# A change to a kernel

A Trainium2 kernel in raw Bass for eight cores. Each change is traced through the code before it is run; then its result is given, and at the end why.

## The inputs

From the reference program:

~~~python
kernel_name = 'mk_conv_seq_d4_conv_nchw512_r2_236206'
~~~

The reference program's inputs, by name, type and shape, before any split over the cores:

~~~text
x: float32 [8, 256, 32, 32]
L0_conv_gn_w: float32 [256]
L0_conv_gn_b: float32 [256]
L0_conv_wq: float32 [256, 256]
L0_conv_bq: float32 [256]
L0_conv_wk: float32 [256, 256]
L0_conv_bk: float32 [256]
L0_conv_wv: float32 [256, 256]
L0_conv_bv: float32 [256]
L0_conv_wp: float32 [256, 256]
L0_conv_bp: float32 [256]
L1_conv_gn_gamma: float32 [256]
L1_conv_gn_beta: float32 [256]
L1_conv_wq: float32 [256, 256]
L1_conv_bq: float32 [256]
L1_conv_wk: float32 [256, 256]
L1_conv_bk: float32 [256]
L1_conv_wv: float32 [256, 256]
L1_conv_bv: float32 [256]
L1_conv_wp: float32 [256, 256]
L1_conv_bp: float32 [256]
L2_conv_Wq: float32 [32, 256]
L2_conv_bq: float32 [32]
L2_conv_Wk: float32 [32, 256]
L2_conv_bk: float32 [32]
L2_conv_Wv: float32 [256, 256]
L2_conv_bv: float32 [256]
L2_conv_gamma: float32 [1]
L3_conv_w_proj: float32 [256, 768]
L3_conv_b_proj: float32 [768]
L3_conv_w_out: float32 [256, 256]
L3_conv_b_out: float32 [256]
~~~

## The kernel

This version passes the check below. Parts that the changes do not touch are left out, as marked.

~~~python
from contextlib import ExitStack
import concourse.bass as bass
from concourse import mybir
F32 = mybir.dt.float32
F32R = mybir.dt.float32r
ALU = mybir.AluOpType
ACT = mybir.ActivationFunctionType
AX_X = mybir.AxisListType.X
CORES = 8
P = 128
C = 256
CT = C // P
N = 1024
NT = N // P
CH = 512
NCH = N // CH
TCH = CH // P
GROUPS = 32
GN_EPS = 1e-6
D = 32
H = 8
HG = P // D
NG = H // HG
ST = 3 * D
SCALE_C = float(C) ** -0.5
SCALE_D = float(D) ** -0.5
DMA = 16
VW = C + 2
BLK = NG * NCH
STEPS3 = BLK * NT
RING3 = 3
PB3 = 5
PAIRS = HG * TCH
SINGLES = NCH * PAIRS
STEP_MAX = SINGLES // NT
LEAD = 4
MAX_FIRST = 4
PV_BANK, DEN_BANK, MAX_BANK = 3, 4, 5
MAX_BANKS = 3
SUM_AT = 4
DIVIDE_AT = 3
DIVIDE_PARTS = 4
ROWS_AT = 4
PROJ_AT = 7
STACKS = [("q", 0, (0,)), ("k", 0, (0,)), ("k", 0, (1,)), ("q", 0, (1,)), ("k", 1, (0, 1)), ("q", 1, (0, 1))]
POOL_STACK = 3
POOL_HEADS = 2
LAG = (2, 2, 3)
EARLY2 = {5: ((0, range(0, 3)),), 6: ((0, range(3, 6)),), 7: ((0, range(6, 8)), (1, range(0, 8)))}
SMALL = {}
for _l in range(2):
    for _name in ("gn_w", "gn_b", "bq", "bk", "bv", "bp"):
        SMALL[_l, _name] = (len(SMALL) * CT, CT)
_at = len(SMALL) * CT
for _key, _width in (((2, "bv"), CT), ((2, "gamma"), 1), ((2, "bq"), 1), ((2, "bk"), 1), ((3, "b"), 3 * NG), ((3, "b_out"), CT)):
    SMALL[_key] = (_at, _width)
    _at += _width
NS = _at
def build(nc, x, consts, small_dram, w_gn, w2, w3, out):
    ctx = ExitStack()
    with ctx:
        def sb(name, shape, dt=F32):
            return ctx.enter_context(nc.sbuf_tensor(name, shape, dt))
        def sem(name):
            return ctx.enter_context(nc.semaphore(name))
        def sems(name, n):
            return [sem(f"{name}{i}") for i in range(n)]
        banks = ctx.enter_context(nc.psum_tensor("banks", [P, 8, CH], F32))
# ... lines 69 to 73 left out
        PB = 3
# ... lines 75 to 99 left out
        def col(l, name):
            at, width = SMALL[l, name]
            return small[:, at:at + width]
# ... lines 103 to 116 left out
        probs3 = [h.rearrange("p t n -> p (t n)"), probs[:, 0:2, :].rearrange("p b n -> p (b n)"), raw23[:, 0:HG * CH],
                  sb("probs3a", [P, HG * CH]), sb("probs3b", [P, HG * CH])]
        probs3 = [b.rearrange("p (h n) -> p h n", h=HG) for b in probs3]
# ... lines 120 to 132 left out
        u_bias_done, o_bias_made, o_bias_done = (sems(n, 2) for n in ("u_bias_done", "o_bias_made", "o_bias_done"))
        out_b_made, out_b_done = sem("out_b_made"), sem("out_b_done")
        gamma_done, ob2_done = sem("gamma_done"), sem("ob2_done")
        w2_hi, w2_lo, w3_hi, w3_lo = sem("w2_hi"), sem("w2_lo"), sem("w3_hi"), sem("w3_lo")
        chain = sem("chain")
        stats_made = sem("stats_made")
        mv_made, gmean_made, gvar_in, gvar_made, ve_made, rstd_made, norm_made = (
            sems(n, 2) for n in ("mv_made", "gmean_made", "gvar_in", "gvar_made", "ve_made", "rstd_made", "norm_made"))
        h_made = sems("h_made", 2)
        hi_done, lo_done = sems("hi_done", 4), sems("lo_done", 4)
        u_made, u_hi_done, u_lo_done = sems("u_made", 3), sems("u_hi_done", 3), sems("u_lo_done", 3)
        v_made, v_hi_done, v_lo_done, t_made = sems("v_made", 3), sems("v_hi_done", 3), sems("v_lo_done", 3), sems("t_made", 2)
        s_made, bias_set, exp_done, rden_done, p_done = (sems(n, 3) for n in ("s_made", "bias_set", "exp_done", "rden_done", "p_done"))
        turn_made, turned_hi, turned_lo = sems("turn_made", 3), sems("turned_hi", 3), sems("turned_lo", 3)
        acc_made, x_new = sems("acc_made", 3), sems("x_new", 3)
        unit_made, unit_hi, unit_full, unit_lo = sem("unit_made"), sem("unit_hi"), sem("unit_full"), sem("unit_lo")
        stacked, pool_stacked, ones_placed = sems("stacked", len(STACKS)), sem("pool_stacked"), sem("ones_placed")
        first_made, first_done = sem("first_made"), sem("first_done")
        max3_made, max3_done, head_max_made, rows_made, rows_done = (sem(n) for n in ("max3_made", "max3_done", "head_max_made", "rows_made", "rows_done"))
        rows_placed = sems("rows_placed", BLK)
        ring3_full, ring3_free, pv3_made, pv3_copied = sem("ring3_full"), sem("ring3_free"), sem("pv3_made"), sem("pv3_copied")
        sum3_done, sum3_used, den3_made = sem("sum3_done"), sem("sum3_used"), sem("den3_made")
        inverted, heads_div, proj_made, out_done, stored = (sem(n) for n in ("inverted", "heads_div", "proj_made", "out_done", "stored"))
        def tile(t):
            return slice(t * P, (t + 1) * P)
        def chunk(ch):
            return slice(ch * CH, (ch + 1) * CH)
        def pair(first):
            return banks[:, first:first + 2, :].rearrange("p a n -> p (a n)")
        def value_banks(j2):
            return 4 + 2 * (j2 % 2)
        def turned_half(part, it, half):
            return turned[:, it // TCH, part, half * TCH:(half + 1) * TCH, tile(it % TCH)]
        def turn_bank(half):
            return banks[:, 4 + half, :].rearrange("p (j n) -> p j n", n=P)
        def halves_turned(it, half):
            return NCH * it + half + 1
        VW_BANK = 4
        BIAS_BANK, BIAS = 6, 8
        FILLER_BANK, FILLERS = 3, (26, 3)
        O_BIAS_BANK = 7
        UNITS = [("q", 0, 0), ("k", 0, 0), ("v", 0, 0), ("v", 0, 1), ("k", 0, 1), ("q", 0, 1),
                 ("q", 1, 0), ("k", 1, 0), ("v", 0, 2), ("v", 0, 3), ("k", 1, 1), ("q", 1, 1)]
        UNIT_BANKS = (0, 1, 6, 7)
        BESIDE = 2
        LATE = 1
        FIRST_BANK = 2
        START3 = [("unit", 2), ("unit", 3), ("unit", 4), ("unit", 5), ("first", 0), ("unit", 6), ("first", 1), ("unit", 7), ("first", 2),
                  ("unit", 8), ("first", 3), ("unit", 9), ("unit", 10)]
        def unit_bank(n):
            return banks[:, UNIT_BANKS[n % len(UNIT_BANKS)], :]
        def qk_before(n):
            return sum(kind != "v" for kind, _, _ in UNITS[:n])
        def unit_whole(k):
            return probs3[PB3 - 1][:, k % HG, :]
        def stack_of(kind, g, ch):
            n = [k == kind and of == g and ch in chunks for k, of, chunks in STACKS].index(True)
            return stacked[n], 3 * DMA * (HG - POOL_HEADS if n == POOL_STACK else HG)
        def unit_index(kind, g, ch):
            return UNITS.index((kind, g, ch))
        RING = []
# ... lines 194 to 197 left out
        def ring(*use):
            n = RING.index(use)
            return n, banks[:, RING_BANK[n], :]
        def ring_before(use):
            return max((n + 1 for n in range(use) if RING_BANK[n] == RING_BANK[use]), default=0)
        def maxima_before(s):
            return min(MAX_FIRST + (STEP_MAX + 2) * s, STEP_MAX * (s + LEAD), (BLK - 1) * SINGLES)
        def maxima_by(s):
            return range(maxima_before(s), maxima_before(s + 1))
        WIDE_FROM = min(s for s in range(STEPS3) if maxima_before(s) == (BLK - 1) * SINGLES) + 1
        four_from = RING.index(("score", WIDE_FROM, 0))
        RING_BANK = [n % RING3 if n < four_from else (MAX_BANK, 0, 1, 2)[(n - four_from) % 4] for n in range(len(RING))]
        def max_bank(c):
            return banks[:, MAX_BANK + c % MAX_BANKS, :]
        def row_bank(n):
            return (ring("rows", n, 0)[1] if n else banks[:, PV_BANK, :])[0:PAIRS, 0:P]
        def proj_bank(t):
            return banks[:, MAX_BANK + 1 + t, :]
        def rows_turned(n):
            return (ring3_full, ring("rows", n, 0)[0] + 1) if n else (rows_made, 1)
        def rows_copied(n):
            return (ring3_free, ring("rows", n, 0)[0] + 1) if n else (rows_done, 1)
        def sum_pairs(s):
            return range((s - SUM_AT) // 2, (s - SUM_AT) // 2 + 1) if s >= SUM_AT and s % 2 == 0 else range(0)
        def stack(eng, n, of_group, done):
            kind, g, chunks = STACKS[n]
            part = "qk".index(kind)
            lo_row, at = (2, 1)[part], slice(chunks[0] * CH, (chunks[-1] + 1) * CH)
            eng.wait_ge(unit_lo, qk_before(unit_index(kind, g, chunks[-1]) + 1))
            for hd in of_group:
                for r in range(3):
                    src = qk3[g][part][r == lo_row][D * hd:D * (hd + 1), at]
                    dst = stacks[g][part][D * r:D * (r + 1), chunks[0]:chunks[-1] + 1, hd, :]
                    src = src.rearrange("p (c n) -> p c n", n=CH)
                    eng.dma_start(dst.bitcast(F32), src.bitcast(F32)).then_inc(done, DMA)
        block = ctx.enter_context(nc.Block())
        @block.sync
        def _(sp):
            for t in range(CT):
                sp.dma_start(xa[:, t, :], x[:, t, :]).then_inc(x_loaded[t], DMA)
            sp.dma_start(raw[:, 0, 0:2], w_gn[0][:, 0:2]).then_inc(wqk_loaded[0], DMA)
            sp.dma_start(raw[:, 0, 2:4], w_gn[0][:, 2:4]).then_inc(wvp_loaded[0], DMA)
# ... lines 240 to 246 left out
            def place_rows(n):
                sp.wait_ge(*rows_copied(n))
                dst = stacks[n // NCH][0][ST:ST + 1, n % NCH, :, :].rearrange("p h (t q) -> p (h t) q", q=P)
                sp.dma_start(dst.bitcast(F32), max_rows[n % 2].bitcast(F32)).then_inc(rows_placed[n], DMA)
# ... lines 251 to 264 left out
        def _(pe):
            mm = nc.tensor.matmul
            def mm3(dst, lhs, rhs, first, last):
                for n, (i, j) in enumerate(((0, 0), (0, 1), (1, 0))):
                    ins = mm(dst, lhs[i], rhs[j], start=first and n == 0, stop=last and n == 2)
                return ins
            def halves(both, *at):
                return [b[at] for b in both]
            full = slice(0, P)
            h_both, u_both, v_both = (h_hi, h_lo), (u_hi, u_lo), (v_hi, v_lo)
            def make_u_weights(l):
                pe.wait_ge(wqk_loaded[l], DMA)
                if l:
                    pe.wait_ge(exp_done[l - 1], NT)
                for t in range(CT):
                    for m in range(CT):
                        ins = mm(banks[:, 0, t * C:(t + 1) * C], raw[:, l, 0, m, tile(t)], raw[:, l, 1, m, :], start=m == 0, stop=m == CT - 1)
                ins.then_inc(uw_made[l], 1)
            def make_v_weights(l, t):
                if t == 0:
                    pe.wait_ge(wvp_loaded[l], DMA)
                for m in range(CT):
                    mm(banks[:, VW_BANK + t, 0:C], raw[:, l, 2, m, tile(t)], raw[:, l, 3, m, :], start=m == 0, stop=m == CT - 1)
            def make_v_weights_bias(l, t):
                for m in range(CT):
                    ins = mm(banks[:, VW_BANK + t, C:VW], raw[:, l, 0, m, tile(t)], col(l, "bk")[:, m:m + 1].to_broadcast([P, VW - C]), start=m == 0, stop=m == CT - 1)
                ins.then_inc(vw_made[l], 1)
            def make_u_bias(l):
                pe.wait_ge(bq_wide_set, l + 1)
                for t in range(CT):
                    for m in range(CT):
                        mm(banks[:, BIAS_BANK, BIAS + t:BIAS + t + 1], raw[:, l, 1, m, tile(t)], col(l, "bq")[:, m:m + 1], start=m == 0, stop=m == CT - 1)
                for m in range(CT):
                    ins = mm(banks[:, BIAS_BANK, BIAS + CT:BIAS + CT + 1], bq_wide[:, l, m, :], col(l, "bk")[:, m:m + 1], start=m == 0, stop=m == CT - 1)
                ins.then_inc(u_bias_made[l], 1)
            def make_o_bias(l):
                pe.wait_ge(v_lo_done[l], 4)
                for t in range(CT):
                    for m in range(CT):
                        ins = mm(banks[:, O_BIAS_BANK, t:t + 1], raw[:, l, 3, m, tile(t)], col(l, "bv")[:, m:m + 1], start=m == 0, stop=m == CT - 1)
                ins.then_inc(o_bias_made[l], 1)
            def make_out_bias():
                pe.wait_ge(out_w_loaded, DMA)
                pe.wait_ge(v_lo_done[2], 1)
                for t in range(CT):
                    for g in range(NG):
                        ins = mm(banks[:, VW_BANK, t:t + 1], out_w[:, g, tile(t)], col(3, "b")[:, 2 * NG + g:2 * NG + g + 1], start=g == 0, stop=g == NG - 1)
                ins.then_inc(out_b_made, 1)
            def group_mean(l):
                pe.wait_ge(mv_made[l], CT)
                mm(banks[:, 6, 0:CT], gmean, mv[:, :, 0], start=True, stop=True).then_inc(gmean_made[l], 1)
            def group_variance(l):
                pe.wait_ge(gvar_in[l], 1)
                mm(banks[:, 7, 0:CT], gmean, vv[:, :], start=True, stop=True).then_inc(gvar_made[l], 1)
# ... lines 319 to 371 left out
            def turn(l, it):
                pe.wait_ge(p_done[l], it + 1)
                for half in range(NCH):
                    if it == 0:
                        pe.wait_ge(v_lo_done[l], 3)
                    else:
                        pe.wait_ge(turned_lo[l], halves_turned(it - 1, half))
                    for j in range(TCH):
                        ins = nc.tensor.transpose(turn_bank(half)[:, j, :], probs[:, it % PB, tile(half * TCH + j)], ident)
                    ins.then_inc(turn_made[l], 1)
# ... lines 382 to 443 left out
            def keep_busy(count):
                for _ in range(count):
                    mm(banks[:, FILLER_BANK, :], filler[:, 0:P], filler, start=True, stop=True)
# ... lines 447 to 466 left out
            def convolve3(n):
                kind, g, at = UNITS[n]
                dst = unit_bank(n)
                pe.wait_ge(lo_done[3], CT * ((at if kind != "v" else at // 2) + 1))
                if n == 0:
                    pe.wait_ge(w3_lo, 3)
# ... lines 473 to 486 left out
                ins.then_inc(unit_made, 1)
            def first_maxima(half, t):
                pe.wait_ge(unit_hi, 1 + unit_index("k", 0, half))
                if half or t:
                    pe.wait_ge(first_done, NCH * (half * TCH + t))
                for hd in range(HG):
                    rows = slice(D * hd, D * (hd + 1))
                    ins = mm(banks[:, FIRST_BANK + hd, :], qk3[0][0][0][rows, tile(t)], qk3[0][1][0][rows, chunk(half)], start=True, stop=True)
                    if hd % 2:
                        ins.then_inc(first_made, 1)
            def row_max3(c):
                n, m = 1 + c // SINGLES, c % SINGLES
                hd, t, half = m // (NCH * TCH), m // NCH % TCH, m % NCH
                g, ch = n // NCH, n % NCH
                if m == 0:
                    pe.wait_ge(*stack_of("q", g, ch))
                    pe.wait_ge(pool_stacked, 3 * POOL_HEADS * DMA)
                    for key_chunk in range(NCH):
                        pe.wait_ge(*stack_of("k", g, key_chunk))
                if c == 0:
                    pe.wait_ge(first_done, 2 * NCH * TCH)
                    pe.wait_ge(unit_hi, len(UNITS))
                    pe.wait_ge(unit_full, qk_before(len(UNITS)))
                if c >= MAX_BANKS:
                    pe.wait_ge(max3_done, c - MAX_BANKS + 1)
                mm(max_bank(c), stacks[g][0][0:ST, ch, hd, tile(t)], stacks[g][1][0:ST, half, hd, :], start=True, stop=True).then_inc(max3_made, 1)
            def turn_max3(n):
                pe.wait_ge(head_max_made, n + 1)
                if n:
                    pe.wait_ge(ring3_free, ring_before(ring("rows", n, 0)[0]))
                mm(row_bank(n), head_max[:, n, :], ident, start=True, stop=True).then_inc(rows_turned(n)[0], 1)
            def score3(s, hd):
                n = s // NT
                g, ch, jt = n // NCH, n % NCH, s % NT
                if jt == 0 and hd == 0:
                    if n == 0:
                        pe.wait_ge(unit_full, qk_before(len(UNITS)))
                        pe.wait_ge(unit_hi, len(UNITS))
                        pe.wait_ge(first_done, 2 * NCH * TCH)
                        pe.wait_ge(*stack_of("q", 0, 0))
# ... lines 527 to 532 left out
                if before:
                    pe.wait_ge(ring3_free, before)
                if use == four_from:
                    pe.wait_ge(max3_done, (BLK - 1) * SINGLES)
                mm(dst, stacks[g][1][0:ST + 1, jt // TCH, hd, tile(jt % TCH)], stacks[g][0][0:ST + 1, ch, hd, :], start=True, stop=True).then_inc(ring3_full, 1)
            def weigh3(s):
                n, jt = s // NT, s % NT
                pe.wait_ge(ring3_free, ring("score", s, HG - 1)[0] + 1)
                if s == 0:
                    pe.wait_ge(rows_done, 1)
                if jt == 0 and n:
                    pe.wait_ge(pv3_copied, n)
                for hd in range(HG):
                    ins = mm(banks[D * hd:D * (hd + 1), PV_BANK, :], v3[:, jt, (n // NCH * HG + hd) * D:(n // NCH * HG + hd + 1) * D],
                             probs3[s % PB3][:, hd, :], start=jt == 0, stop=jt == NT - 1)
                ins.then_inc(pv3_made, 1)
            def add_denominators(s, first, last):
                for hd in range(HG):
                    ins = mm(banks[D * hd:D * (hd + 1), DEN_BANK, :], ones[:, :], probs3[s % PB3][:, hd, :], start=first, stop=last)
                return ins
            def denominators(k):
                n, at = k // (NT // 2), k % (NT // 2)
                pe.wait_ge(sum3_done, k + 1)
                if at == 0 and n:
                    pe.wait_ge(inverted, (DIVIDE_PARTS - 1) * (n - 1) + 1)
                ins = add_denominators(2 * k, at == 0, at == NT // 2 - 1)
                ins.then_inc(sum3_used, 1)
            def project(ch, t, groups):
                pe.wait_ge(heads_div, groups[-1] * NCH + ch + 1)
                if ch:
                    pe.wait_ge(out_done, t + 1)
                elif t == 0:
                    pe.wait_ge(max3_done, (BLK - 1) * SINGLES)
                for group in groups:
                    ins = mm(proj_bank(t), out_w[:, group, tile(t)], heads[:, group, chunk(ch)], start=group == 0, stop=group == NG - 1)
                if groups[-1] == NG - 1:
                    ins.then_inc(proj_made, 1)
            weigh(2, 1, 0, range(NT // 2))
            for n in range(BESIDE):
                convolve3(n)
            weigh(2, 1, 0, range(NT // 2, NT))
            first_maxima(0, 0)
            weigh(2, 1, 1, range(3))
            first_maxima(0, 1)
# ... lines 577 to 583 left out
                else:
                    first_maxima(1, n)
            turn_max3(0)
            for n in range(len(UNITS) - LATE, len(UNITS)):
                convolve3(n)
            for c in range(maxima_before(0)):
                row_max3(c)
            for s in range(STEPS3):
                n, jt = s // NT, s % NT
                maxima = list(maxima_by(s))
                for hd in range(HG):
                    score3(s, hd)
                    for c in maxima[hd:hd + 1]:
                        row_max3(c)
                for c in maxima[HG:]:
                    row_max3(c)
                if s:
                    weigh3(s - 1)
                for k in sum_pairs(s):
                    denominators(k)
                if jt == ROWS_AT and n + 1 < BLK:
                    turn_max3(n + 1)
                if n == BLK - 1 and jt == PROJ_AT:
                    for t in range(CT):
                        project(0, t, range(NG))
            for t in range(CT):
                project(1, t, range(1))
            denominators(STEPS3 // 2 - 2)
            add_denominators(STEPS3 - 2, False, False)
            pe.wait_ge(ring3_free, ring("score", STEPS3 - 1, HG - 1)[0] + 1)
            add_denominators(STEPS3 - 1, False, True).then_inc(den3_made, 1)
            weigh3(STEPS3 - 1)
            for t in range(CT):
                project(1, t, range(1, NG))
        @block.scalar
        def _(act):
            run = nc.scalar.activation
            act.dma_start(small[:, :], small_dram).then_inc(small_loaded, DMA)
            act.dma_start(ident_mean[:, :, :], consts).then_inc(consts_loaded, DMA)
            def split_u_weights(l):
                act.wait_ge(uw_made[l], 1)
                run(u_w[0].rearrange("p t c -> p (t c)"), banks[:, 0, :], ACT.Copy).then_inc(uw_hi_done[l], 1)
            def split_v_weights(l):
                act.wait_ge(vw_made[l], CT)
                run(v_w[0][:, :, :], banks[:, VW_BANK:VW_BANK + CT, 0:VW], ACT.Copy).then_inc(vw_hi_done[l], 1)
            def normalise(l, ch):
                act.wait_ge(norm_made[l], 1)
                for t in range(CT):
                    run(h_hi[:, t, chunk(ch)], xa[:, t, chunk(ch)], ACT.Identity, bias=gn_t[:, t:t + 1], scale=gn_s[:, t:t + 1]).then_inc(hi_done[l], 1)
            def split_input(l, ch, tiles=range(CT)):
                for t in tiles:
                    act.wait_ge(x_new[l - 1], CT * ch + t + 1)
                    run(h_hi[:, t, chunk(ch)], xa[:, t, chunk(ch)], ACT.Copy).then_inc(hi_done[l], 1)
            def split_u(l, k):
                which, ch = k % 2, k // 2
                act.wait_ge(u_made[l], k + 1)
                if l < 2:
                    if k == 0:
                        act.wait_ge(u_bias_done[l], 1)
                    run(u_hi[:, which, chunk(ch)], banks[:, k, :], ACT.Identity, bias=u_b[:, l, which:which + 1]).then_inc(u_hi_done[l], 1)
                else:
                    run((q2, k2)[which][:, chunk(ch)], banks[0:ST, k, :], ACT.Identity, bias=col(2, ("bq", "bk")[which])[0:ST, :]).then_inc(u_hi_done[l], 1)
            def split_values(l, j2):
                act.wait_ge(v_made[l], j2 + 1)
                first = value_banks(j2)
                run(v_hi[:, 2 * j2:2 * j2 + 2, :], banks[:, first:first + 2, 0:C], ACT.Copy).then_inc(v_hi_done[l], 1)
            def exps(l, it):
                act.wait_ge(bias_set[l], it + 1)
                if it >= PB:
                    act.wait_ge(turn_made[l], halves_turned(it - PB, NCH - 1))
                run(probs[:, it % PB, :], pair(2 * (it % 2)), ACT.Exp, bias=bias[:, it:it + 1], scale=SCALE_C if l < 2 else 1.0,
                    accum_out=den[:, it:it + 1]).then_inc(exp_done[l], 1)
            def split_turned(l, it):
                for half in range(NCH):
                    act.wait_ge(turn_made[l], halves_turned(it, half))
                    run(turned_half(0, it, half), turn_bank(half), ACT.Copy).then_inc(turned_hi[l], 1)
            def attend(l):
                if l < 2:
# ... lines 662 to 693 left out
            attend(0)
            act.wait_ge(w2_loaded, DMA)
            run(qk_w2[0].rearrange("p a t c -> p (a t c)"), raw_qk2, ACT.Copy).then_inc(w2_hi, 1)
            act.wait_ge(gamma_done, 1)
            run(v_w2[0].rearrange("p t c -> p (t c)"), gamma_wv, ACT.Copy).then_inc(w2_hi, 1)
            split_u_weights(1)
# ... lines 700 to 702 left out
            split_input(2, 0)
            act.wait_ge(w3_loaded, DMA)
            for part in range(3):
                run(w_qkv3[0][:, part], raw3[:, part], ACT.Copy).then_inc(w3_hi, 1)
# ... lines 707 to 709 left out
            def unit_high(n):
                kind, g, at = UNITS[n]
                act.wait_ge(unit_made, n + 1)
                if kind == "v":
                    run(v3[:, 2 * at:2 * at + 2, :].rearrange("p t c -> p (t c)"), unit_bank(n), ACT.Copy).then_inc(unit_hi, 1)
                else:
                    part = "qk".index(kind)
                    run(qk3[g][part][0][:, chunk(at)], unit_bank(n), ACT.Identity, bias=col(3, "b")[:, part * NG + g:part * NG + g + 1]).then_inc(unit_hi, 1)
            def unit_entire(n):
                kind, g, at = UNITS[n]
                if kind == "v":
                    return
                part, k = "qk".index(kind), qk_before(n)
                if k >= HG:
                    act.wait_ge(unit_lo, k - HG + 1)
                run(unit_whole(k), unit_bank(n), ACT.Identity, bias=col(3, "b")[:, part * NG + g:part * NG + g + 1]).then_inc(unit_full, 1)
            def copy_rows(n):
                act.wait_ge(*rows_turned(n))
                if n >= 2:
                    act.wait_ge(rows_placed[n - 2], DMA)
                run(max_rows[n % 2], row_bank(n), ACT.Copy, scale=-1.0).then_inc(rows_copied(n)[0], 1)
            def exp3(s):
                if s == PB3 - 1:
                    act.wait_ge(unit_lo, qk_before(len(UNITS)))
                if s >= PB3:
                    before = s - PB3
                    act.wait_ge(pv3_made, before + 1)
                    if before % 2:
                        act.wait_ge(sum3_done, before // 2 + 1)
                    else:
                        act.wait_ge(sum3_used, before // 2 + 1)
                for hd in range(HG):
                    use, src = ring("score", s, hd)
                    act.wait_ge(ring3_full, use + 1)
                    run(probs3[s % PB3][:, hd, :], src, ACT.Exp, scale=SCALE_D).then_inc(ring3_free, 1)
            def copy_heads(n):
                act.wait_ge(pv3_made, (n + 1) * NT)
                if n:
                    act.wait_ge(heads_div, n)
                run(heads_raw, banks[:, PV_BANK, :], ACT.Copy).then_inc(pv3_copied, 1)
            for n in range(BESIDE):
                unit_high(n)
            for n in range(BESIDE):
                unit_entire(n)
            split_input(3, 1)
            for n in range(BESIDE, len(UNITS) - LATE):
                unit_high(n)
                unit_entire(n)
            copy_rows(0)
            for n in range(len(UNITS) - LATE, len(UNITS)):
                unit_high(n)
                unit_entire(n)
# ... lines 762 to 769 left out
        def _(pool):
            tt = nc.gpsimd.tensor_tensor
            pool.wait_ge(set_for_pool, 1)
            pool.wait_ge(small_loaded, DMA)
            for l in range(2):
                tt(bq_wide[:, l, :, :], ones[:, 0:1].unsqueeze(2).to_broadcast([P, CT, P]), col(l, "bq").unsqueeze(2).to_broadcast([P, CT, P]),
                   ALU.mult).then_inc(bq_wide_set, 1)
            def attend(l):
                for it in range(NT):
                    pool.wait_ge(exp_done[l], it + 1)
                    tt(rden[:, it:it + 1], den[:, it:it + 1], neg_one[:, :], ALU.pow).then_inc(rden_done[l], 1)
                    pool.wait_ge(rden_done[l], it + 1)
                    tt(probs[:, it % PB, :], probs[:, it % PB, :], rden[:, it:it + 1].to_broadcast([P, N]), ALU.mult).then_inc(p_done[l], 1)
            for l in range(3):
                if l < 2:
                    pool.wait_ge(ve_made[l], 1)
                    tt(rstd[:, :], ve[:, :], neg_half[:, :], ALU.pow).then_inc(rstd_made[l], 1)
                if l == 0:
                    pool.wait_ge(w2_loaded, DMA)
                    tt(gamma_wv, raw_v2, col(2, "gamma").to_broadcast([P, CT * C]), ALU.mult).then_inc(gamma_done, 1)
                attend(l)
            def place_ones(g):
                pool.wait_ge(acc_made[2], CT * (g + 1))
                nc.gpsimd.memset(stacks[g][1][ST:ST + 1, :, :].bitcast(F32), 1.0).then_inc(ones_placed, 1)
                pool.wait_ge(ones_placed, g + 1)
            def unit_low(n):
                kind, g, at = UNITS[n]
                if kind == "v":
                    return
                hi, lo = qk3[g]["qk".index(kind)]
                pool.wait_ge(unit_full, qk_before(n) + 1)
                tt(lo[:, chunk(at)], unit_whole(qk_before(n)), hi[:, chunk(at)].bitcast(F32), ALU.subtract).then_inc(unit_lo, 1)
            place_ones(0)
            for n in range(BESIDE):
                unit_low(n)
            pool.wait_ge(hi_done[3], CT + 1)
            tt(h_lo[:, 0, chunk(1)], xa[:, 0, chunk(1)], h_hi[:, 0, chunk(1)].bitcast(F32), ALU.subtract).then_inc(lo_done[3], 1)
            for n in range(BESIDE, len(UNITS)):
                unit_low(n)
                if UNITS[n] == ("q", 0, 1):
                    stack(pool, POOL_STACK, range(POOL_HEADS), pool_stacked)
            pool.wait_ge(unit_lo, qk_before(len(UNITS)))
            for g in range(1, NG):
                place_ones(g)
            def sum_pair(k):
                pool.wait_ge(ring3_free, ring("score", 2 * k + 1, HG - 1)[0] + 1)
                pool.wait_ge(pv3_made, 2 * k + 1)
                both, other = (probs3[s % PB3].rearrange("p h n -> p (h n)") for s in (2 * k, 2 * k + 1))
                tt(both, both, other, ALU.add).then_inc(sum3_done, 1)
            def divide_heads(n):
                pool.wait_ge(inverted, (DIVIDE_PARTS - 1) * (n + 1))
                pool.wait_ge(pv3_copied, n + 1)
                tt(heads[:, n // NCH, chunk(n % NCH)], heads_raw, rden3[:, :], ALU.mult).then_inc(heads_div, 1)
            for k in range(STEPS3 // 2 - 1):
                sum_pair(k)
                if k % (NT // 2) == 1 and k > 1:
                    divide_heads(k // (NT // 2) - 1)
        @block.vector
        def _(dve):
            tt, ts, stt = nc.vector.tensor_tensor, nc.vector.tensor_scalar, nc.vector.scalar_tensor_tensor
            links = [0]
            def link(ins):
                links[0] += 1
                ins.then_inc(chain, 1)
                dve.wait_ge(chain, links[0])
# ... lines 835 to 839 left out
            def statistics(ch, tiles=range(CT)):
                for t in tiles:
                    nc.vector.bn_stats(stats[:, t, ch, :], xa[:, t, chunk(ch)]).then_inc(stats_made, 1)
            def normalise(l):
# ... lines 844 to 846 left out
                dve.wait_ge(gmean_made[l], 1)
                tt(dm[:, :], mv[:, :, 0], banks[:, 6, 0:CT], ALU.subtract).then_inc(chain, 1)
                nc.vector.tensor_copy(gm[:, :], banks[:, 6, 0:CT])
                links[0] += 1
                dve.wait_ge(chain, links[0])
                link(tt(dm[:, :], dm[:, :], dm[:, :], ALU.mult))
                tt(vv[:, :], dm[:, :], mv[:, :, 1], ALU.add).then_inc(gvar_in[l], 1)
                dve.wait_ge(gvar_made[l], 1)
                ts(ve[:, :], banks[:, 7, 0:CT], GN_EPS, None, ALU.add).then_inc(ve_made[l], 1)
                if l:
                    split_u_weights(l)
# ... lines 858 to 864 left out
            def split_normalised(l, ch):
                for t in range(CT):
                    ts(h[:, t, chunk(ch)], xa[:, t, chunk(ch)], gn_s[:, t:t + 1], gn_t[:, t:t + 1], ALU.mult, ALU.add).then_inc(h_made[l], 1)
                if l == 0 and ch == 0:
                    split_u_weights(0)
                for t in range(CT):
                    part = ch * CT + t + 1
                    dve.wait_ge(h_made[l], part)
                    dve.wait_ge(hi_done[l], part)
                    tt(h_lo[:, t, chunk(ch)], h[:, t, chunk(ch)], h_hi[:, t, chunk(ch)].bitcast(F32), ALU.subtract).then_inc(lo_done[l], 1)
            def split_input(l, ch, tiles=range(CT)):
                for t in tiles:
                    dve.wait_ge(hi_done[l], ch * CT + t + 1)
                    tt(h_lo[:, t, chunk(ch)], xa[:, t, chunk(ch)], h_hi[:, t, chunk(ch)].bitcast(F32), ALU.subtract).then_inc(lo_done[l], 1)
            def split_u_weights(l):
                dve.wait_ge(uw_hi_done[l], 1)
                tt(u_w[1].rearrange("p t c -> p (t c)"), banks[:, 0, :], u_w[0].rearrange("p t c -> p (t c)").bitcast(F32), ALU.subtract).then_inc(uw_lo_done[l], 1)
            def split_v_weights(l):
                dve.wait_ge(vw_hi_done[l], 1)
                tt(v_w[1][:, :, :], banks[:, VW_BANK:VW_BANK + CT, 0:VW], v_w[0][:, :, :].bitcast(F32), ALU.subtract).then_inc(vw_lo_done[l], 1)
            def keep_u_bias(l):
                dve.wait_ge(u_bias_made[l], 1)
                nc.vector.tensor_copy(u_b[:, l, :], banks[:, BIAS_BANK, BIAS:BIAS + CT])
                nc.vector.tensor_copy(t_b[:, l:l + 1], banks[:, BIAS_BANK, BIAS + CT:BIAS + CT + 1]).then_inc(u_bias_done[l], 1)
            def keep_o_bias(l):
                dve.wait_ge(o_bias_made[l], 1)
                tt(o_b[:, l, :], banks[:, O_BIAS_BANK, 0:CT], col(l, "bp"), ALU.add).then_inc(o_bias_done[l], 1)
            def keep_out_bias():
                dve.wait_ge(out_b_made, 1)
                tt(out_b[:, :], banks[:, VW_BANK, 0:CT], col(3, "b_out"), ALU.add).then_inc(out_b_done, 1)
            def split_u(l, k):
                which, ch = k % 2, k // 2
                dve.wait_ge(u_hi_done[l], k + 1)
                if l < 2:
                    stt(out=u_lo[:, which, chunk(ch)], in0=banks[:, k, :], scalar=u_b[:, l, which:which + 1],
                        in1=u_hi[:, which, chunk(ch)].bitcast(F32), op0=ALU.add, op1=ALU.subtract).then_inc(u_lo_done[l], 1)
                else:
                    rows = (slice(2 * D, 3 * D), slice(D, 2 * D))[which]
                    low = u_hi[rows, which, chunk(ch)]
                    stt(out=low, in0=banks[rows, k, :], scalar=col(2, ("bq", "bk")[which])[rows, :], in1=low.bitcast(F32),
                        op0=ALU.add, op1=ALU.subtract).then_inc(u_lo_done[l], 1)
            def split_values(l, j2):
                first = value_banks(j2)
                dve.wait_ge(v_hi_done[l], j2 + 1)
                if l < 2:
                    ts(t_row[:, 2 * j2:2 * j2 + 2].unsqueeze(2), banks[:, first:first + 2, C:C + 1], t_b[:, l:l + 1], None, ALU.add).then_inc(t_made[l], 1)
                tt(v_lo[:, 2 * j2:2 * j2 + 2, :], banks[:, first:first + 2, 0:C], v_hi[:, 2 * j2:2 * j2 + 2, :].bitcast(F32), ALU.subtract).then_inc(v_lo_done[l], 1)
            def row_maximum(l, it):
                at = slice(it, it + 1)
                dve.wait_ge(s_made[l], it + 1)
                if l == 2:
                    nc.vector.tensor_reduce(bias[:, at], pair(2 * (it % 2)), AX_X, ALU.max, negate=True).then_inc(bias_set[l], 1)
                else:
                    link(nc.vector.tensor_reduce(row_max[:, at], pair(2 * (it % 2)), AX_X, ALU.max))
                    dve.wait_ge(t_made[l], it // 2 + 1)
                    link(tt(full_max[:, at], row_max[:, at], t_row[:, at], ALU.add))
                    stt(out=bias[:, at], in0=full_max[:, at], scalar=t_row[:, at], in1=neg_scale[:, :], op0=ALU.subtract, op1=ALU.mult).then_inc(bias_set[l], 1)
            def split_turned(l, it):
                for half in range(NCH):
                    dve.wait_ge(turned_hi[l], halves_turned(it, half))
                    tt(turned_half(1, it, half), turn_bank(half), turned_half(0, it, half).bitcast(F32), ALU.subtract).then_inc(turned_lo[l], 1)
            def finish(l, ch, mt):
                dve.wait_ge(acc_made[l], ch * CT + mt + 1)
                stt(out=xa[:, mt, chunk(ch)], in0=banks[:, 6 + mt, :], scalar=o_b[:, l, mt:mt + 1], in1=xa[:, mt, chunk(ch)],
                    op0=ALU.add, op1=ALU.add).then_inc(x_new[l], 1)
            def attend(l):
                if l < 2:
# ... lines 932 to 981 left out
            dve.wait_ge(w2_hi, 1)
            tt(qk_w2[1].rearrange("p a t c -> p (a t c)"), raw_qk2, qk_w2[0].rearrange("p a t c -> p (a t c)").bitcast(F32), ALU.subtract).then_inc(w2_lo, 1)
            dve.wait_ge(w2_hi, 2)
            tt(v_w2[1].rearrange("p t c -> p (t c)"), gamma_wv, v_w2[0].rearrange("p t c -> p (t c)").bitcast(F32), ALU.subtract).then_inc(w2_lo, 1)
            for t in range(CT):
                finish(0, 1, t)
# ... lines 988 to 995 left out
            for part in range(3):
                dve.wait_ge(w3_hi, part + 1)
                tt(w_qkv3[1][:, part], raw3[:, part], w_qkv3[0][:, part].bitcast(F32), ALU.subtract).then_inc(w3_lo, 1)
            finish(1, 1, 0)
            finish(1, 1, 1)
# ... lines 1001 to 1003 left out
            split_input(3, 0)
            def row_max3(c):
                n, m = 1 + c // SINGLES, c % SINGLES
                dve.wait_ge(max3_made, c + 1)
                nc.vector.tensor_reduce(half_max[:, n % 2, m // NCH, m % NCH:m % NCH + 1], max_bank(c), AX_X, ALU.max).then_inc(max3_done, 1)
                if m == SINGLES - 1:
                    dve.wait_ge(max3_done, c + 1)
                    join_halves(n)
            def join_halves(n):
                nc.vector.tensor_reduce(head_max[:, n, :], half_max[:, n % 2, :, :], AX_X, ALU.max).then_inc(head_max_made, 1)
            def first_maxima(half, t):
                of_heads = half_max[:, 0, :, half].rearrange("p (h t) -> p h t", h=HG)
                for at in range(0, HG, 2):
                    dve.wait_ge(first_made, NCH * (half * TCH + t) + at // 2 + 1)
                    nc.vector.tensor_reduce(of_heads[:, at:at + 2, t], banks[:, FIRST_BANK + at:FIRST_BANK + at + 2, :], AX_X, ALU.max).then_inc(first_done, 1)
            def invert_denominators(n, part):
                if part == 0:
                    if n < BLK - 1:
                        dve.wait_ge(sum3_used, (n + 1) * (NT // 2))
                    else:
                        dve.wait_ge(den3_made, 1)
                    if n:
                        dve.wait_ge(heads_div, n)
                    nc.vector.transpose(rden3[:, :], banks[:, DEN_BANK, :]).then_inc(inverted, 1)
                else:
                    dve.wait_ge(inverted, (DIVIDE_PARTS - 1) * n + part)
                    if part == 1:
                        nc.vector.reciprocal(rden_turned[:, :], rden3[:, :].rearrange("p (b d) -> p b d", d=D)[:, :, 0]).then_inc(inverted, 1)
                    else:
                        nc.vector.transpose(rden3[:, :], rden_turned[:, :].unsqueeze(2).to_broadcast([P, CH // D, D])).then_inc(inverted, 1)
            def divide_last():
                n = BLK - 1
                dve.wait_ge(inverted, (DIVIDE_PARTS - 1) * BLK)
                dve.wait_ge(pv3_made, STEPS3)
                tt(heads[:, n // NCH, chunk(n % NCH)], banks[:, PV_BANK, :], rden3[:, :], ALU.mult).then_inc(heads_div, 1)
            def add_projection(ch, t):
                dve.wait_ge(proj_made, ch * CT + t + 1)
                stt(out=xa[:, t, chunk(ch)], in0=proj_bank(t), scalar=out_b[:, t:t + 1], in1=xa[:, t, chunk(ch)],
                    op0=ALU.add, op1=ALU.add).then_inc(out_done, 1)
            first_maxima(0, 0)
            finish(2, 1, 0)
            first_maxima(0, 1)
            first_maxima(0, 2)
            finish(2, 1, 1)
            dve.wait_ge(lo_done[3], CT + 1)
            split_input(3, 1, [1])
            first_maxima(0, 3)
            for t in range(TCH):
                first_maxima(1, t)
            dve.wait_ge(first_done, 2 * NCH * TCH)
            join_halves(0)
            for c in range(maxima_before(0)):
                row_max3(c)
            for s in range(STEPS3):
                n, jt = s // NT, s % NT
                maxima = list(maxima_by(s))
                for c in maxima[0:2]:
                    row_max3(c)
                if n and 0 <= jt - DIVIDE_AT < DIVIDE_PARTS - 1:
                    invert_denominators(n - 1, jt - DIVIDE_AT)
                for c in maxima[2:]:
                    row_max3(c)
            for t in range(CT):
                add_projection(0, t)
            for part in range(DIVIDE_PARTS - 1):
                invert_denominators(BLK - 1, part)
            divide_last()
            for t in range(CT):
                add_projection(1, t)
def kernel(**inputs):
    import numpy as np
    import concourse.bacc as bacc
    from concourse.bass_utils import run_bass_kernel_spmd
    inputs = {name: np.asarray(a) for name, a in inputs.items()}
    nc = bacc.Bacc("TRN2", target_bir_lowering=False, num_devices=1, dynamic_dma_scratch_size=1024)
    def tiles(w):
        return w.reshape(-1, P, w.shape[-1]).transpose(1, 0, 2)
    def columns(v):
        return v.reshape(-1, P).T
# ... lines 1083 to 1093 left out
    small += [np.tile(inputs[f"L2_conv_{name}"], P // D).reshape(P, 1) for name in ("bq", "bk")]
# ... lines 1095 to 1098 left out
    stacked = [tiles(np.tile(inputs[f"L2_conv_{name}"].T, (1, 3))).reshape(P, CT * ST) for name in ("Wq", "Wk")]
# ... lines 1100 to 1103 left out
    aps = {name: nc.dram_tensor(f"in_{name}", a.shape, F32, kind="ExternalInput").ap() for name, a in arrays.items()}
    x = nc.dram_tensor("in_x", (P, CT, N), F32, kind="ExternalInput").ap()
    out = nc.dram_tensor("out", (P, CT, N), F32, kind="ExternalOutput").ap()
# ... lines 1107 to 1112 left out
~~~

## The check

Each version is built for the chip and then run in the instruction-level simulator with its race detector on. The run must end, and the outputs must be finite and agree with the reference within bounds. A version can fail by a data race, a semaphore race, a deadlock, NaN or inf, wrong values, a read of memory that it has not written, or a refusal by the build. The simulator fills memory that was never written with NaN and refuses most reads of bytes that still belong to an earlier tile.

## Change 1, to the kernel above

~~~diff
--- before.py
+++ after.py
@@ -38,6 +38,9 @@
 PV_BANK, DEN_BANK, MAX_BANK = 3, 4, 5
 MAX_BANKS = 3
 SUM_AT = 4
+QUADS = range(1, 7)
+QUAD_AT = 6
+ALONE_FROM = 5
 DIVIDE_AT = 3
 DIVIDE_PARTS = 4
 ROWS_AT = 4
@@ -151,7 +154,7 @@
         max3_made, max3_done, head_max_made, rows_made, rows_done = (sem(n) for n in ("max3_made", "max3_done", "head_max_made", "rows_made", "rows_done"))
         rows_placed = sems("rows_placed", BLK)
         ring3_full, ring3_free, pv3_made, pv3_copied = sem("ring3_full"), sem("ring3_free"), sem("pv3_made"), sem("pv3_copied")
-        sum3_done, sum3_used, den3_made = sem("sum3_done"), sem("sum3_used"), sem("den3_made")
+        sum3_done, sum3_carried, sum3_used, den3_made = sem("sum3_done"), sem("sum3_carried"), sem("sum3_used"), sem("den3_made")
         inverted, heads_div, proj_made, out_done, stored = (sem(n) for n in ("inverted", "heads_div", "proj_made", "out_done", "stored"))
         def tile(t):
             return slice(t * P, (t + 1) * P)
@@ -217,8 +220,26 @@
             return (ring3_full, ring("rows", n, 0)[0] + 1) if n else (rows_made, 1)
         def rows_copied(n):
             return (ring3_free, ring("rows", n, 0)[0] + 1) if n else (rows_done, 1)
-        def sum_pairs(s):
-            return range((s - SUM_AT) // 2, (s - SUM_AT) // 2 + 1) if s >= SUM_AT and s % 2 == 0 else range(0)
+        SUMS = []
+        for _k in range(STEPS3 // 2 - 1):
+            if _k // 2 not in QUADS:
+                SUMS.append((2 * _k + SUM_AT, _k))
+            elif _k % 2:
+                SUMS.append((4 * (_k // 2) + QUAD_AT, _k))
+        def sums_at(s):
+            return [g for g, (at, _) in enumerate(SUMS) if at == s]
+        def sums_through(n):
+            return sum(k < (n + 1) * NT // 2 for _, k in SUMS)
+        def sum_used(s):
+            return [k for _, k in SUMS].index(s // 2) + 1
+        def carried(k):
+            return k % 2 == 1 and k // 2 in QUADS
+        def pool_heads(k):
+            return HG // 2 if carried(k) and k // 2 < ALONE_FROM else 0
+        def adds_done(k):
+            return sum(1 + (pool_heads(i) > 0) for i in range(k + 1))
+        def quads_through(q):
+            return sum(i <= q for i in QUADS)
         def stack(eng, n, of_group, done):
             kind, g, chunks = STACKS[n]
             part = "qk".index(kind)
@@ -550,12 +571,14 @@
                 for hd in range(HG):
                     ins = mm(banks[D * hd:D * (hd + 1), DEN_BANK, :], ones[:, :], probs3[s % PB3][:, hd, :], start=first, stop=last)
                 return ins
-            def denominators(k):
-                n, at = k // (NT // 2), k % (NT // 2)
-                pe.wait_ge(sum3_done, k + 1)
-                if at == 0 and n:
+            def denominators(g):
+                k = SUMS[g][1]
+                n = k // (NT // 2)
+                first, last = g == 0 or SUMS[g - 1][1] // (NT // 2) < n, n < BLK - 1 and g + 1 == sums_through(n)
+                pe.wait_ge(sum3_done, adds_done(k))
+                if first and n:
                     pe.wait_ge(inverted, (DIVIDE_PARTS - 1) * (n - 1) + 1)
-                ins = add_denominators(2 * k, at == 0, at == NT // 2 - 1)
+                ins = add_denominators(2 * k, first, last)
                 ins.then_inc(sum3_used, 1)
             def project(ch, t, groups):
                 pe.wait_ge(heads_div, groups[-1] * NCH + ch + 1)
@@ -599,8 +622,8 @@
                     row_max3(c)
                 if s:
                     weigh3(s - 1)
-                for k in sum_pairs(s):
-                    denominators(k)
+                for g in sums_at(s):
+                    denominators(g)
                 if jt == ROWS_AT and n + 1 < BLK:
                     turn_max3(n + 1)
                 if n == BLK - 1 and jt == PROJ_AT:
@@ -608,7 +631,7 @@
                         project(0, t, range(NG))
             for t in range(CT):
                 project(1, t, range(1))
-            denominators(STEPS3 // 2 - 2)
+            denominators(len(SUMS) - 1)
             add_denominators(STEPS3 - 2, False, False)
             pe.wait_ge(ring3_free, ring("score", STEPS3 - 1, HG - 1)[0] + 1)
             add_denominators(STEPS3 - 1, False, True).then_inc(den3_made, 1)
@@ -735,9 +758,13 @@
                     before = s - PB3
                     act.wait_ge(pv3_made, before + 1)
                     if before % 2:
-                        act.wait_ge(sum3_done, before // 2 + 1)
+                        act.wait_ge(sum3_done, adds_done(before // 2))
+                    elif carried(before // 2 + 1):
+                        act.wait_ge(sum3_carried, quads_through(before // 4))
+                        if pool_heads(before // 2 + 1):
+                            act.wait_ge(sum3_done, adds_done(before // 2) + 1)
                     else:
-                        act.wait_ge(sum3_used, before // 2 + 1)
+                        act.wait_ge(sum3_used, sum_used(before))
                 for hd in range(HG):
                     use, src = ring("score", s, hd)
                     act.wait_ge(ring3_full, use + 1)
@@ -812,8 +839,15 @@
             for g in range(1, NG):
                 place_ones(g)
             def sum_pair(k):
+                pool.wait_ge(pv3_made, 2 * k + 1)
+                if pool_heads(k):
+                    of_pool = slice(HG - pool_heads(k), HG)
+                    half, pair_sum = (probs3[s % PB3][:, of_pool, :].rearrange("p h n -> p (h n)") for s in (2 * k, 2 * k - 2))
+                    tt(half, half, pair_sum, ALU.add).then_inc(sum3_done, 1)
+                    pool.wait_ge(sum3_done, adds_done(k) - 1)
+                if carried(k):
+                    pool.wait_ge(sum3_carried, quads_through(k // 2))
                 pool.wait_ge(ring3_free, ring("score", 2 * k + 1, HG - 1)[0] + 1)
-                pool.wait_ge(pv3_made, 2 * k + 1)
                 both, other = (probs3[s % PB3].rearrange("p h n -> p (h n)") for s in (2 * k, 2 * k + 1))
                 tt(both, both, other, ALU.add).then_inc(sum3_done, 1)
             def divide_heads(n):
@@ -1019,7 +1053,7 @@
             def invert_denominators(n, part):
                 if part == 0:
                     if n < BLK - 1:
-                        dve.wait_ge(sum3_used, (n + 1) * (NT // 2))
+                        dve.wait_ge(sum3_used, sums_through(n))
                     else:
                         dve.wait_ge(den3_made, 1)
                     if n:
@@ -1040,6 +1074,13 @@
                 dve.wait_ge(proj_made, ch * CT + t + 1)
                 stt(out=xa[:, t, chunk(ch)], in0=proj_bank(t), scalar=out_b[:, t:t + 1], in1=xa[:, t, chunk(ch)],
                     op0=ALU.add, op1=ALU.add).then_inc(out_done, 1)
+            def carry_pair(q):
+                k = 2 * q + 1
+                dve.wait_ge(sum3_done, adds_done(k - 1))
+                dve.wait_ge(pv3_made, 2 * k + 1)
+                of_dve = slice(0, HG - pool_heads(k))
+                half, pair_sum = (probs3[s % PB3][:, of_dve, :].rearrange("p h n -> p (h n)") for s in (2 * k, 2 * k - 2))
+                tt(half, half, pair_sum, ALU.add).then_inc(sum3_carried, 1)
             first_maxima(0, 0)
             finish(2, 1, 0)
             first_maxima(0, 1)
@@ -1057,6 +1098,8 @@
             for s in range(STEPS3):
                 n, jt = s // NT, s % NT
                 maxima = list(maxima_by(s))
+                if s % 4 == 0 and s // 4 - 1 in QUADS:
+                    carry_pair(s // 4 - 1)
                 for c in maxima[0:2]:
                     row_max3(c)
                 if n and 0 <= jt - DIVIDE_AT < DIVIDE_PARTS - 1:
~~~

### Trace

1. The hunks in order.
 - Constants: `QUADS = range(1, 7)`, `QUAD_AT = 6`, `ALONE_FROM = 5`.
 - A new semaphore, `sum3_carried`.
 - `sum_pairs` is replaced by `SUMS`, `sums_at`, `sums_through`, `sum_used`, `carried`, `pool_heads`, `adds_done` and `quads_through`.
 - PE `denominators(g)`: bank 4 (`DEN_BANK`), `sum3_done`, `inverted`, `sum3_used`.
 - The PE loop and tail now call by `g`.
 - ACT `exp3`: new reuse waits for slots of `probs3`.
 - Pool `sum_pair`: the `pv3_made` wait moves up, and a half-width add on `probs3[2k % 5]` and `probs3[(2k-2) % 5]` is added.
 - DVE `invert_denominators`: new count.
 - DVE `carry_pair(q)` and its call at `s % 4 == 0`.

2. The lists. BLK = 4, NT = 8, STEPS3 = 32, HG = 4. `SUMS` is (4,0), (6,1), (10,3), (14,5), (18,7), (22,9), (26,11), (30,13), (32,14). `sums_through` gives 3, 5, 7, 9. `pool_heads` is 2 for k = 3, 5, 7, 9 and 0 for all others, including k = 11 and 13. `adds_done` for k = 0..14 is 1, 2, 3, 5, 6, 8, 9, 11, 12, 14, 15, 16, 17, 18, 19. The Pool issues one increment per pair plus one per half add, in that order, so the numbers match.

3. Does the accumulation in bank 4 start and end once per block? `first` holds at g = 0, 3 (k=5, after k=3), 5 (k=9) and 7 (k=13). `last` holds at g = 2, 4, 6; block 3 ends with `add_denominators(STEPS3 - 1, False, True)`. Entry 8 is at step 32, outside the loop, and is called once by `denominators(len(SUMS) - 1)`. Each block is covered: block 0 adds pair 0, pair 1 and quad 1; block 3 adds quad 6, pair 14 and steps 30 and 31. The start at g = 3 waits `inverted` >= 1, so the old bank contents have been read. This closes.

4. Is a slot overwritten early by `exp3`? For s = 9, before = 4, k+1 = 3 is carried. ACT waits `sum3_carried` >= `quads_through(1)` = 1 and `sum3_done` >= `adds_done(2) + 1` = 4, the half add of k = 3. Both readers of slot 4 are done. For s = 11, before = 6, it waits `sum3_used` >= 3, the PE read of quad 1. For s = 29, before = 24, it waits `sum3_carried` >= 6; the Pool has no heads there. For s = 31, before = 26, it waits `sum3_used` >= 8, issued at PE step 30. For odd before, for example s = 12, before = 7, it waits `sum3_done` >= 5, the full add of pair 3. These close.

5. Does the DVE carry race? For q = 1, k = 3: `dve.wait_ge(sum3_done, adds_done(k - 1))` is 3, so pair 2 is summed in slot 4. `pv3_made` >= 7 puts PE's read of slot 6 % 5 = 1 before the in-place write. DVE takes heads 0 and 1, Pool heads 2 and 3, disjoint columns. The Pool's full add waits `sum3_carried` >= 1. Both DVE inputs are SBUF tensors starting at partition 0, so the Trainium skill's different-quadrant hang for two Vector inputs does not arise. For q = 5, `of_dve` is all four heads. This closes.

6. Can these waits close a cycle? At DVE step 8 the carry needs weigh3(6), issued at PE step 7, whose maxima DVE has already served. Pool `sum_pair(5)` needs `sum3_carried` 2 at DVE step 12, which needs `sum3_done` 6 from pair 4, earlier on Pool. `divide_heads(0)` needs `inverted` 3, DVE steps 11 to 13, and only then does the carry at 16 need `sum3_done` 9. The carry at 28 needs `pv3_made` 27 from PE step 27. No cycle appears. Parts of `score3` and the ACT main loop are left out.

7. Is the Pool's half add ordered after the data it reads? In `sum_pair(3)` the lines are `pool.wait_ge(pv3_made, 2 * k + 1)`, that is 7, then `tt(half, half, pair_sum, ALU.add)`. `pair_sum` is `probs3[4]`, heads 2 and 3. Its writer is the Pool instruction just before, `tt(both, both, other, ALU.add).then_inc(sum3_done, 1)` of `sum_pair(2)`, which raises `sum3_done` to 3. The wait `pool.wait_ge(sum3_done, adds_done(k) - 1)`, value 4, stands after the half add. It guards the full add, not the half add's own read.

8. Could `pv3_made` >= 7 carry that order indirectly? weigh3(6) is in PE step 7. PE's latest `sum3_done` wait by then is pair 1 at step 6, value 2. exp3(6) has before = 1 and waits `sum3_done` >= 1. exp3(7) has before = 2 and waits `sum3_used` >= 2, again pair 1. DVE first waits `sum3_done` >= 3 in `carry_pair(1)` at step 8, after the maxima of step 7 on which PE depends. So no path brings `sum3_done` 3 to the Pool before the half add.

9. A middle trip, k = 5: `pv3_made` >= 11, but `sum3_done` >= 6 is needed. exp3(10) gives 3, and exp3(11) gives `sum3_used` 3, which stands on `sum3_done` 5. The last trip, k = 9, has the same form: 12 is needed from pair 8 and nothing before the half add waits for it. `divide_heads` runs only after k = 5, 9 and 13, so it never falls between the even pair and its half add.

10. Does queue order on Pool settle it? The Trainium skill's GPSIMD page says consecutive Pool instructions are no barrier between Q7 cores, and that completion gates only what waits on the semaphore. Its stated stale case is a read of partitions written by a different core. Here each core reads its own partitions, so stale bytes on silicon are not established. The order still rests on no semaphore. The code waits on such a dependence elsewhere: `pool.wait_ge(rden_done[l], it + 1)` between the two adds in `attend`, and the wait after the half add itself. A detector that wants a completed write before a read would report slot 4 at k = 3.

11. Space and legality: no new buffer, one more semaphore. The sliced head ranges merge as contiguous columns, and Pool touches SBUF only. Nothing here fails.

12. Weighing. Counts, bank groups, slot reuse and the DVE half hold. The one fault is the Pool's half add reading the pair sum of the Pool instruction in front of it, with the wait on `sum3_done` placed too late; it is met first at k = 3. The forecast is a data race on `probs3`. The remaining doubt is whether same-core, same-partition Pool order is accepted as sufficient.

Verdict before the run: it fails with a data race (chance of passing: 29 in 100).

### Result

The version failed with a data race.

~~~text
RaceCondition: Single-core race (core 0)
READ(probs3b) without proper synchronization with prior op WRITE(probs3b) which is Pool instruction #78, but this READ is only synchronized with Pool instructions through #77.
Prior Instruction I-3044 :  PL TensorTensor wait:S[ring3_free]>=25 out=[dt.float32@probs3b_set:[[2048, 128], [1, 2048]]] in=[dt.float32@probs3b_set:[[2048, 128], [1, 2048]], dt.float32@h_set:[[2048, 128], [1, 2048]]] op=AluOpType.add  update:S[sum3_done]++1
Current Instruction I-3046 :  PL TensorTensor wait:S[pv3_made]>=7 out=[dt.float32@probs_set+1024:[[3072, 128], [1, 1024]]] in=[dt.float32@probs_set+1024:[[3072, 128], [1, 1024]], dt.float32@probs3b_set+1024:[[2048, 128], [1, 1024]]] op=AluOpType.add  update:S[sum3_done]++1
~~~

## Trying a fix

Step 7 found this fault. Pool instruction #78 (`ring3_free` >= 25) is the full add of `sum_pair(2)`, writing `probs3b`, slot 4; the `pv3_made` >= 7 instruction is the half add of `sum_pair(3)`. It needs `sum3_done` >= 3 first, and likewise 6, 9 and 12 for k = 5, 7, 9.

~~~diff
--- before.py
+++ after.py
@@ -843,4 +843,5 @@
                 if pool_heads(k):
                     of_pool = slice(HG - pool_heads(k), HG)
+                    pool.wait_ge(sum3_done, adds_done(k - 1))
                     half, pair_sum = (probs3[s % PB3][:, of_pool, :].rearrange("p h n -> p (h n)") for s in (2 * k, 2 * k - 2))
                     tt(half, half, pair_sum, ALU.add).then_inc(sum3_done, 1)
~~~

The new wait puts the completion of the full add of pair k - 1 before the half add for k = 3, 5, 7 and 9. Its values 3, 6, 9 and 12 count only increments of earlier Pool instructions, so it cannot deadlock, and no count changes. The other slot waits, `carry_pair` and the bank 4 groups recount correctly. What remains is a second race that the first one hid, or one resting on the left-out lines of `score3`. Chance of passing: 88 in 100.

The patched version passed the check.

The run confirms that the added wait closes the reported race; no second fault showed, and the patched version was not run on a chip. The patch cures the fault and keeps every part of the change. It gives up the chance that a Q7 core begins a half add before all cores have finished the full add in front of it.

## Why change 1 failed

The message reports that the half add of `sum_pair(3)` reads `probs3b`, which Pool instruction #78, the full add of `sum_pair(2)`, wrote, while the read is synchronized with Pool instructions only through #77. No wait before the read, direct or through another engine, covered the completion of #78, and the checker did not take issue order on the Pool queue for completion. Before the change no Pool add in `sum_pair` read another's output, so `ring3_free` and `pv3_made` sufficed. Whether a chip would be harmed is unclear: each core reads its own partitions here, and the Trainium skill's GPSIMD page names stale bytes across different cores.

The trace in hindsight. The forecast before the first run was right, and step 7 decided it. Steps 8 and 9 then ruled out an indirect order. Two remarks beside the main line are wrong, and neither bears on the verdict. Step 10 speaks of "the two adds in `attend`", but the wait on `rden_done[l]` there stands between a power (`ALU.pow`) and a multiply (`ALU.mult`). Step 2's "in that order" reads the wrong way round within one call: in `sum_pair(k)` the half add's increment comes before the full add's, as the count of 4 in step 4 assumes. The first result settles the doubt of steps 10 and 12: the checker does not accept Pool queue order between these two instructions, even on the same partitions. The trace named no second fault, and the pass of the patched version supports steps 3 to 6 in the simulator, including the parts of `score3` and the ACT loop that step 6 noted as left out.

To carry over. When an added Pool instruction reads what an earlier Pool instruction wrote, check that an explicit drain or some wait before the read, on the writer's completion semaphore or on a later event that itself follows that completion, orders the write first; a wait of the right kind placed after the reader protects only what follows it.
